# A change to a kernel

A Trainium2 kernel in raw Bass. Each change is traced through the code before it is run; then its result is given, and at the end why.

## The inputs

From the reference program:

~~~python
kernel_name = 'mk_prb_d1_jaxref_r8_bd8a87'
~~~

The reference program's inputs, by name, type and shape:

~~~text
L0_attn_x: float32 [8, 512, 128]
L0_attn_W1q: float32 [128, 128]
L0_attn_b1q: float32 [128]
L0_attn_W2q: float32 [128, 128]
L0_attn_b2q: float32 [128]
L0_attn_W1k: float32 [128, 128]
L0_attn_b1k: float32 [128]
L0_attn_W2k: float32 [128, 128]
L0_attn_b2k: float32 [128]
L0_attn_W1v: float32 [128, 128]
L0_attn_b1v: float32 [128]
L0_attn_W2v: float32 [128, 128]
L0_attn_b2v: float32 [128]
L0_attn_ln_w: float32 [128]
L0_attn_ln_b: float32 [128]
L0_ffn_Ws1: float32 [128, 512]
L0_ffn_bs1: float32 [512]
L0_ffn_Ws2: float32 [256, 128]
L0_ffn_bs2: float32 [128]
L0_ffn_We1: float32 [12, 128, 768]
L0_ffn_be1: float32 [12, 768]
L0_ffn_We2: float32 [12, 384, 128]
L0_ffn_be2: float32 [12, 128]
L0_ffn_Wr: float32 [128, 12]
L0_ffn_br: float32 [12]
~~~

## The kernel

This version passes the check below. Parts that the changes do not touch are left out, as marked.

~~~python
import concourse.bass as bass
from concourse import mybir
from contextlib import ExitStack
P = 128
BATCH, SEQ, D = 8, 512, 128
TOKENS = BATCH * SEQ
TPB = SEQ // P
TILES = TOKENS // P
E, TOP = 12, 2
HS, HR = 2 * D, 3 * D
CS, CR = HS // P, HR // P
SLOTS = 256
SUB = SLOTS // P
EXPERT_TILES = (TOP * TOKENS + E * (SLOTS - 1)) // SLOTS
LEAST_TILES = TOP * TOKENS // SLOTS
EMPTY_TILES = EXPERT_TILES - LEAST_TILES
REGION = TOKENS + SLOTS
SLOT_ROWS = (E + 1) * REGION
WIDE = D + 4
PADS = (E + EMPTY_TILES) * SLOTS
RESULT_ROWS = TOP * TOKENS + PADS
EPS = 1e-5
GUESS = float(0x5F3759DF)
ROOTS = 3
INV_SCALE = 1.0 / float(128 * 256) ** 0.5
INV_TAU = 1.0 / 1.5
EIGHT = 8
GROUPS = ((0, 1), (1, 1), (2, 2), (4, 2), (6, 2))
LAST = len(GROUPS) - 1
GT = 2 * TPB
# ... lines 31 to 37 stand in the diff
ROWS_AHEAD = 5
UP_BANKS = (4, 5, 6, 7)
AHEAD = 3
PAIRS = ((6, 7), (0, 1), (4, 5))
SETS = ((0, 1, 2, 3), (4, 5, 6, 7))
STATS_AT = {1: 7}
MOMENTS_AT = {0: 0, 3: 1}
SHIFT_AT = {2: 0, 8: 1}
NORMAL_FROM = 3
SCALE_AT = {NORMAL_FROM + (b + 1) * TPB: b for b in range(BATCH)}
# ... lines 48 to 59 stand in the diff
C_BEFORE = 0
C_BR = C_BEFORE + P
C_NO = C_BR + E
C_KEEP1 = C_NO + EG
C_KEEP2 = C_KEEP1 + E * (TPB + 1)
C_BASE = C_KEEP2 + E * (GT + 1)
C_ROUTE = C_BASE + EG
C_MASK = 0
C_TILE = C_MASK + P
# ... lines 69 to 72 left out
B_ALL = B_S1 + 2 * CS
# ... lines 74 to 82 left out
def block_kernel(nc, x, first_consts, route_consts, last_consts, bias_cols, bias_rows, w1, w2, ws1, ws2, expert1, expert2,
# ... lines 84 to 86 left out
    ALU, ACT, AX = mybir.AluOpType, mybir.ActivationFunctionType, mybir.AxisListType
    ds = bass.ds
    x_tiled = x.rearrange("b (t p) d -> p (b t) d", p=P)
    out_tiled = out.rearrange("b (t p) d -> p (b t) d", p=P)
# ... lines 91 to 96 left out
    with ctx:
# ... lines 98 to 101 left out
        def sems(*names):
            return [sem(n) for n in names]
        x_all = sb("x_all", [P, TILES, D])
# ... lines 105 to 111 left out
        y_in_sb = [home.rearrange("p (k t d) -> p k t d", k=TOP, d=D) for home in
# ... lines 113 to 120 left out
        ws2_sb = sb("ws2_sb", [P, CS, D])
        cst1, cst2, cst3 = sb("cst1", [P, C_FIRST]), sb("cst2", [P, C_ROUTE]), sb("cst3", [P, C_LAST])
        bcol, brow = sb("bcol", [P, B_ALL]), sb("brow", [P, R_ALL])
        ident, wr_sb = cst1[:, C_ID:C_ID + P], cst1[:, C_WR:C_WR + E]
        br, expert_no = cst2[:, C_BR:C_BR + E], cst2[:, C_NO:C_NO + EG]
        keep = [cst2[:, C_KEEP1:C_KEEP2], cst2[:, C_KEEP2:C_BASE]]
        base = cst2[:, C_BASE:C_BASE + EG]
        mask, tile_no = cst3[:, C_MASK:C_MASK + P], cst3[:, C_TILE:C_TILE + EXPERT_TILES * E]
# ... lines 129 to 135 left out
        shared_act = sb("shared_act", [P, 2, CS, SEQ])
# ... lines 137 to 139 left out
        tiles_f, tile_end = sb("tiles_f", [P, E]), sb("tile_end", [P, E])
        cnt_i, tiles_i, pad_at = (sb(n, [P, E], i32) for n in ("cnt_i", "tiles_i", "pad_at"))
        owner_f, began_f = sb("owner_f", [P, EXPERT_TILES]), sb("began_f", [P, EXPERT_TILES])
        owner_at, start_at = sb("owner_at", [P, EXPERT_TILES], i32), sb("start_at", [P, EXPERT_TILES], i32)
        homes_i, landed = sb("homes_i", [P, ROW_RING], i32), sb("landed", [P, ROW_RING], i32)
# ... lines 145 to 155 left out
        ended, since = (e1_sb[n][:, 0:EXPERT_TILES * E] for n in (1, 2))
        e2_sb = [sb(f"down{k}", [P, W_ALL]) for k in range(WEIGHT_RING)]
        e1_hi, e1_lo = ([xT[:, u * W_UP:(u + 1) * W_UP] for u in range(2)] for xT in (xT_hi, xT_lo))
        xsT_hi, xsT_lo = ([parts[:, u * SLOTS:(u + 1) * SLOTS] for u in range(2)] for parts in (parts_hi, parts_lo))
        xs_sb = [room[1][:, u * SUB * WIDE:(u + 1) * SUB * WIDE].rearrange("p (s w) -> p s w", s=SUB) for u in range(ROW_RING)]
        eact = room[0][:, 0:2 * CR * SLOTS].rearrange("p (u c s) -> p u c s", u=2, c=CR)
        egate = gate_sb[:, :, :].rearrange("p a (b s) -> p (a b) s", s=SLOTS)
        ys_sb = h_sb[:, :, :].rearrange("p a (u s d) -> p (a u) s d", s=SUB, d=D)
        bank = [ctx.enter_context(nc.psum_tensor(f"bank{i}", [P, 512], fp32)) for i in range(8)]
        first_in, route_in, last_in, cols_in, rows_in, w1_in, w2_in, shared_in = sems(
            "first_in", "route_in", "last_in", "cols_in", "rows_in", "w1_in", "w2_in", "shared_in")
        x_in = [sem(f"x_in{g}") for g in range(len(GROUPS))]
        a_two = [sem(f"a_two{g}") for g in range(len(GROUPS))]
        set_up, numbered, cast, w1_high, w1_low, ws1_high, ws1_low, q_bias, ln_bias = sems(
            "set_up", "numbered", "cast", "w1_high", "w1_low", "ws1_high", "ws1_low", "q_bias", "ln_bias")
        a_stat, a_step, a_var, a_rstd, a_shift = sems("a_stat", "a_step", "a_var", "a_rstd", "a_shift")
# ... lines 172 to 179 stand in the diff
        x_add = sem("x_add")
        c_d, c_k, c_s, c_mask, c_key, c_sum, c_state, c_o, c_out, c_stat, c_step, c_var, c_root, c_shift, c_on, c_w = sems(
            "c_d", "c_k", "c_s", "c_mask", "c_key", "c_sum", "c_state", "c_o", "c_out", "c_stat", "c_step", "c_var", "c_root", "c_shift", "c_on", "c_w")
        e_x = [sem(f"e_x{u}") for u in range(ROW_RING)]
        e_s = [sem(f"e_s{u}") for u in range(ROW_RING)]
        e_w1, e_w2 = ([sem(f"{n}{k}") for k in range(WEIGHT_RING)] for n in ("e_w1", "e_w2"))
        e_tr, e_xhi, e_whi, e_lo = sems("e_tr", "e_xhi", "e_whi", "e_lo")
        e_up, e_gate, e_act, e_y, e_bias, e_yev = sems("e_up", "e_gate", "e_act", "e_y", "e_bias", "e_yev")
        f_pool, stored = sems("f_pool", "stored")
# ... lines 189 to 194 stand in the diff
        def ready(g):
            return GROUPS[g][0] + GROUPS[g][1]
        def shared_banks(b, c):
            if b < AHEAD - 1:
                return bank[4 + c], bank[c]
            if b == AHEAD - 1:
                return bank[4 + 2 * c], bank[5 + 2 * c]
            if (b, c) == (AHEAD, 0):
                return bank[0], bank[1]
            return bank[4 + c], bank[6 + c]
        def down_bank(b):
# ... lines 206 to 211 stand in the diff
            return 16 * SUB * (j // ROW_RING + 1)
        def evacuated(m):
            return 2 * (m // 3) + m % 3 + 1
        own_scores = [s_all[:, u, 0:SEQ] for u in range(2)]
        keys_by_token = [s_all[:, u, SEQ:SEQ + (TPB - 1) * P] for u in range(2)]
        state = [s_all[:, u, SEQ + (TPB - 1) * P:SEQ + 2 * (TPB - 1) * P] for u in range(2)]
        block = ctx.enter_context(nc.Block())
        @block.sync
        def _(sp):
            def load_x(g):
                sp.dma_start(x_all[:, tiles_of(g), :], x_tiled[:, tiles_of(g), :]).then_inc(x_in[g], 16)
            load_x(0)
            sp.dma_start(cst1[:, :], first_consts).then_inc(first_in, 16)
            load_x(1)
            sp.dma_start(w1_sb[:, :, :], w1.rearrange("n p d -> p n d")).then_inc(w1_in, 16)
            load_x(2)
            sp.dma_start(cst2[:, :], route_consts).then_inc(route_in, 16)
            sp.dma_start(bcol[:, :], bias_cols).then_inc(cols_in, 16)
            sp.dma_start(w2_sb[:, :, :], w2.rearrange("n p d -> p n d")).then_inc(w2_in, 16)
            load_x(3)
            sp.dma_start(brow[:, :], bias_rows).then_inc(rows_in, 16)
            load_x(4)
            def copy_rows(g):
                sp.wait_ge(a_xn, ready(g))
                sp.wait_ge(a_xn_act, ready(g))
                sp.dma_start(wide[1][:, tiles_of(g), 0:D], xn[:, tiles_of(g), :]).then_inc(a_two[g], 16)
            copy_rows(0)
            copy_rows(1)
            sp.dma_start(ws1_sb[:, :], ws1).then_inc(shared_in, 16)
            sp.dma_start(ws2_sb[:, :, :], ws2.rearrange("(c p) d -> p c d", p=P)).then_inc(shared_in, 16)
            copy_rows(2)
            sp.dma_start(cst3[:, :], last_consts).then_inc(last_in, 16)
            copy_rows(3)
            sp.dma_start(slot_x[E * REGION:E * REGION + EMPTY_TILES * SLOTS, :], pads[E * SLOTS:PADS, :]).then_inc(padded, 16)
            copy_rows(4)
            def load_weights(j):
                k = j % WEIGHT_RING
                rows = ds(sp.value_load(owner_at[0:1, j:j + 1], min_val=0, max_val=(E - 1) * P), P)
                if j >= WEIGHT_RING:
                    sp.wait_ge(e_yev, SUB * (j - WEIGHT_RING + 1))
                sp.dma_start(e1_sb[k][:, :], expert1_rows[rows, :]).then_inc(e_w1[k], 16)
                sp.dma_start(e2_sb[k][:, :], expert2_rows[rows, :]).then_inc(e_w2[k], 16)
            def load_rows(j):
                rows = ds(sp.value_load(start_at[0:1, j:j + 1], min_val=0, max_val=SLOT_ROWS - SLOTS), SLOTS)
                if j >= ROW_RING:
# ... lines 257 to 266 stand in the diff
                sp.wait_ge(pushed[g], 16 * TOP * TPB * GROUPS[g][1])
            for j in range(ROWS_AHEAD):
                load_rows(j)
            for j in range(EXPERT_TILES):
                if j + ROWS_AHEAD < EXPERT_TILES:
                    load_rows(j + ROWS_AHEAD)
                if j + WEIGHT_RING < EXPERT_TILES:
                    load_weights(j + WEIGHT_RING)
            counts = [sp.value_load(landed[0:1, at:at + 1], min_val=16 * SUB * (LEAST_TILES // ROW_RING),
                                    max_val=16 * SUB * ((EXPERT_TILES + ROW_RING - 1) // ROW_RING)) for at in range(ROW_RING)]
            for u in range(ROW_RING):
                sp.wait_ge(e_s[u], counts[ROW_RING - 1 - u])
            for b in LOADS:
                sp.dma_start(y_in_sb[b], result_tiled[:, :, b * TPB:(b + 1) * TPB, :]).then_inc(y_in[b], 16)
            for b in STORES:
                if b in SUMMED:
                    sp.wait_ge(x_add, SUMMED[b])
# ... lines 284 to 292 stand in the diff
            nc.gpsimd.memset(ones16[:, :], 1.0).then_inc(set_up, 1)
            nc.gpsimd.memset(zeros16[:, :], 0.0).then_inc(set_up, 1)
            nc.gpsimd.memset(ones_e[:, :], 1.0).then_inc(set_up, 1)
            nc.gpsimd.memset(marks[0][:, :, :], 0.0).then_inc(set_up, 1)
            for k in range(TOP):
                nc.gpsimd.iota(wide[k][:, :, D:WIDE].bitcast(u32), [[1, TILES], [0, WIDE - D]], base=k * TOKENS,
# ... lines 299 to 304 left out
            def push(g, k):
                pool.wait_ge(r_slot, g + 1)
                pool.wait_ge(a_xn, ready(g))
                pool.wait_ge(a_xn_act, ready(g))
                pool.wait_ge(r_weight, TOP * (g + 1))
# ... lines 310 to 314 left out
            def scatter_rows(j):
                for s in range(SUB):
                    pool.wait_ge(e_yev, SUB * j + s + 1)
# ... lines 318 to 327 left out
            pool.wait_ge(numbered, TOP)
# ... lines 329 to 336 left out
            def add_experts(n, b):
                pool.wait_ge(x_add, EARLIER)
                pool.wait_ge(y_in[b], 16)
                for k in range(TOP):
                    if k:
                        pool.wait_ge(f_pool, TOP * n + k)
                    nc.gpsimd.tensor_tensor(batch(x_all, b), batch(x_all, b), y_in_sb[b][:, k, :, :], ALU.add).then_inc(f_pool, 1)
# ... lines 344 to 346 left out
        def _(act):
            act.wait_ge(set_up, 5)
            nc.scalar.activation(table_in[:, :], half_neg[:, 0:1], ACT.Gelu)
            def a_normal(b):
                act.wait_ge(a_shift, [b < f + n for f, n in GROUPS].index(True) + 1)
                for t in range(b * TPB + 2, (b + 1) * TPB):
                    last = nc.scalar.activation(xn[:, t, :], x_all[:, t, :], ACT.Identity, bias=shift[:, t:t + 1],
                                                scale=rstd[:, t:t + 1])
                last.then_inc(a_xn_act, 1)
# ... lines 356 to 377 left out
            def lean_of(g):
                at = tiles_of(g)
                act.wait_ge(r_gap, g + 1)
                nc.scalar.activation(lean[:, at], gap[:, at], ACT.Tanh, scale=0.5 * INV_TAU).then_inc(r_lean, 1)
            act.wait_ge(w1_in, 16)
            nc.scalar.activation(w1_hi[:, :, :], w1_sb[:, :, :], ACT.Copy).then_inc(w1_high, 1)
            a_normal(0)
            a_out(0)
            a_normal(1)
            act.wait_ge(cols_in, 16)
            nc.scalar.mul(qbias[:, :], bcol[:, B_2:B_2 + 1], INV_SCALE).then_inc(q_bias, 1)
            act.wait_ge(q_bias, 1)
            gelu(0)
            a_out(1)
            for m in range(ITEMS):
# ... lines 393 to 398 stand in the diff
                    lean_of(0)
                    a_normal(2)
                if n < 2:
                    evac(m)
                if n == 1 and b + 2 < BATCH:
                    a_out(b + 2)
                if m in LEAN_AT:
                    lean_of(LEAN_AT[m])
                if n == 2 and b + 3 < BATCH:
                    a_normal(b + 3)
# ... lines 409 to 411 left out
            def shared_gate(b, c):
                n = CS * b + c
                act.wait_ge(d_g, n + 1)
                if b:
                    act.wait_ge(d_act, n - CS + 1)
                nc.scalar.activation(gate_sb[:, c, :], shared_banks(b, c)[0][:, :], ACT.Gelu,
                                     bias=bcol[:, B_S1 + CS + c:B_S1 + CS + c + 1]).then_inc(d_gate, 1)
            def keys_out(b, at):
# ... lines 420 to 422 left out
                nc.scalar.activation(keys_by_token[b % 2], bank[at][:, 0:(TPB - 1) * P], ACT.Copy).then_inc(c_key, 1)
            def attention_out(b, at):
                act.wait_ge(c_o, b + 1)
                nc.scalar.activation(batch(o_all, b), bank[at][:, :].rearrange("p (t d) -> p t d", d=D), ACT.Copy).then_inc(c_out, 1)
# ... lines 427 to 436 left out
            def weight_high(j):
                k = j % WEIGHT_RING
                act.wait_ge(e_w1[k], 16 * (j // WEIGHT_RING) + 16)
# ... lines 440 to 442 left out
            def rows_high(j):
                act.wait_ge(e_tr, j + 1)
                nc.scalar.activation(xsT_hi[j % 2], bank[2][:, 0:SLOTS], ACT.Copy).then_inc(e_xhi, 1)
            def expert_gate(j, c):
                m = CR * j + c
                if c == 0:
                    act.wait_ge(e_w2[j % WEIGHT_RING], 16 * (j // WEIGHT_RING) + 16)
                act.wait_ge(e_up, m + 1)
                if m == 0:
                    act.wait_ge(d_act, CS * AHEAD + 1)
                nc.scalar.activation(egate[:, m % 4, :], bank[UP_BANKS[m % 4]][:, 0:SLOTS], ACT.Gelu,
                                     bias=e2_sb[j % WEIGHT_RING][:, CR + c:CR + c + 1]).then_inc(e_gate, 1)
# ... lines 455 to 459 left out
            for b in range(BATCH):
                if b + 2 < BATCH:
                    keys_out(b + 2, PAIRS[(b + 2) % 3][1])
                if b == BATCH - 3:
                    act.wait_ge(d_a, CS * (AHEAD - 1))
# ... lines 465 to 494 left out
        def _(dve):
            steps = [0]
            def begun(ins):
                steps[0] += 1
                ins.then_inc(r_step, 1)
            def settle():
                dve.wait_ge(r_step, steps[0])
            def step(ins):
                begun(ins)
                settle()
# ... lines 505 to 521 left out
            def a_stats(g):
                at = tiles_of(g)
                dve.wait_ge(x_in[g], 16)
                for t in range(at.start, at.stop):
                    last = nc.vector.bn_stats(stats[:, t, :], x_all[:, t, :])
# ... lines 527 to 537 left out
            def a_normal(b):
                for t in range(b * TPB, b * TPB + 2):
                    last = nc.vector.tensor_scalar(xn[:, t, :], x_all[:, t, :], mean[:, t:t + 1], rstd[:, t:t + 1],
                                                   ALU.subtract, ALU.mult)
                last.then_inc(a_xn, 1)
            roots = [0]
            def rooting(ins):
                roots[0] += 1
                ins.then_inc(r_root, 1)
            def rooted():
                dve.wait_ge(r_root, roots[0])
# ... lines 549 to 568 left out
            def a_low(b):
                dve.wait_ge(a_hi, b + 1)
                at = slice(b * SEQ, (b + 1) * SEQ)
                nc.vector.tensor_tensor(xT_lo[:, at], xnT[b], xT_hi[:, at].bitcast(fp32), ALU.subtract).then_inc(a_lo, 1)
            def weights(g):
                at = tiles_of(g)
                dve.wait_ge(numbered, TOP)
                dve.wait_ge(r_lean, g + 1)
                for k in range(TOP):
                    nc.vector.tensor_scalar(wide[k][:, at, D + 1], lean[:, at], 0.5 if k else -0.5, 0.5, ALU.mult, ALU.add).then_inc(r_weight, 1)
            def values(b):
                m = 3 * b + 2
                dve.wait_ge(b_o, m + 1)
                nc.vector.tensor_tensor(batch(v_all, b), bank[2 + m % 2][:, :].rearrange("p (t d) -> p t d", d=D),
                                        over_tiles(brow[:, R_B2V:R_B2V + D]), ALU.add).then_inc(b_v, 1)
# ... lines 584 to 601 left out
            def best_values(g):
                q = Group(g)
                settle()
                for t in range(q.n):
                    last = nc.vector.max(q.best[:, t, :], q.lg[:, t * E:(t + 1) * E])
                begun(last)
            def best_places(g):
                q = Group(g)
                settle()
                for t in range(q.n):
                    last = nc.vector.max_index(q.best_at[:, t, :], q.best[:, t, :], q.lg[:, t * E:(t + 1) * E])
                begun(last)
            def chosen(g):
                q = Group(g)
                settle()
                for k in range(TOP):
                    last = nc.vector.tensor_tensor(q.et(q.choice[:, k, :]), q.expert_no, q.over_e(q.best_at[:, :, k]), ALU.is_equal)
                begun(last)
            def marked(g):
                q = Group(g)
                settle()
                begun(nc.vector.tensor_tensor(marks[g][:, :, 1:q.n + 1], q.et(q.choice[:, 0, :]), q.et(q.choice[:, 1, :]), ALU.add))
            def counted(g):
                q = Group(g)
                settle()
                nc.vector.tensor_tensor_scan(cum[g][:, :, :].rearrange("p e t -> p (e t)"), keep[GROUPS[g][1] - 1],
                                             marks[g][:, :, :].rearrange("p e t -> p (e t)"), 0.0, ALU.mult, ALU.add).then_inc(r_cum, 1)
                nc.vector.tensor_tensor(gap[:, q.at], q.best[:, :, 1], q.best[:, :, 0], ALU.subtract).then_inc(r_gap, 1)
            def carried(g):
                if g < LAST:
                    q = Group(g)
                    dve.wait_ge(r_cum, g + 1)
                    step(nc.vector.tensor_copy(marks[g + 1][:, :, 0], cum[g][:, :, q.n]))
            def choose(g):
                logits_out(g)
                best_values(g)
                best_places(g)
                chosen(g)
# ... lines 640 to 651 stand in the diff
                marked(g)
                root_step(other)
                counted(g)
                root_square(other)
                carried(g)
                root_slope(other)
                root_step(other)
                root_square(other)
                root_slope(other)
                root_step(other)
            def place(g):
                q = Group(g)
                dve.wait_ge(r_rank, g + 1)
                nc.vector.tensor_tensor(q.et(q.pos), q.et(q.bank[:, 0:E * q.n]), q.base, ALU.add).then_inc(r_pos, 1)
                dve.wait_ge(r_pos, g + 1)
                step(nc.vector.tensor_tensor(q.picked.rearrange("p (k n) -> p k n", k=TOP), q.choice,
                                             q.pos.unsqueeze(1).to_broadcast([P, TOP, E * q.n]), ALU.mult))
                step(nc.vector.tensor_reduce(slot_f[:, :, q.at], q.picked.rearrange("p (k e t) -> p k t e", k=TOP, t=q.n), AX.X, ALU.add))
                nc.vector.tensor_copy(slot[:, :, q.at], slot_f[:, :, q.at]).then_inc(r_slot, 1)
            def je(ap):
# ... lines 672 to 697 stand in the diff
                dve.wait_ge(d_a, n + 1)
                dve.wait_ge(d_gate, n + 1)
                if b >= 2 and c == 0:
                    dve.wait_ge(d_y, b - 1)
                nc.vector.scalar_tensor_tensor(shared_act[:, b % 2, c, :], shared_banks(b, c)[1][:, :], bcol[:, B_S1 + c:B_S1 + c + 1],
                                               gate_sb[:, c, :], ALU.add, ALU.mult).then_inc(d_act, 1)
            adds = [0]
            last_add = [0] * BATCH
            def added(b, ins):
                adds[0] += 1
                last_add[b] = adds[0]
                ins.then_inc(x_add, 1)
            def add_bias(b):
                dve.wait_ge(ln_bias, 1)
                dve.wait_ge(x_add, last_add[b])
                added(b, nc.vector.tensor_tensor(batch(x_all, b), batch(x_all, b), over_tiles(lnb_bs2), ALU.add))
            def add_shared(b):
                dve.wait_ge(d_y, b + 1)
                dve.wait_ge(x_add, last_add[b])
                added(b, nc.vector.tensor_tensor(batch(x_all, b), batch(x_all, b),
                                                 down_bank(b)[:, :].rearrange("p (t d) -> p t d", d=D), ALU.add))
            def scores_diag(b, at):
# ... lines 720 to 722 left out
                nc.vector.tensor_tensor(own_scores[b % 2].rearrange("p (t s) -> p t s", s=P),
                                        bank[at][:, :].rearrange("p (t s) -> p t s", s=P), over_tiles(mask), ALU.mult).then_inc(c_mask, 1)
            def states_out(b, at):
# ... lines 726 to 728 left out
                to = state[b % 2]
                nc.vector.tensor_copy(to[:, 0:P], bank[at][:, 0:P]).then_inc(c_sum, 1)
                dve.wait_ge(c_sum, 2 * b + 1)
                nc.vector.tensor_tensor(to[:, P:2 * P], bank[at][:, P:2 * P], to[:, 0:P], ALU.add).then_inc(c_sum, 1)
                dve.wait_ge(c_sum, 2 * b + 2)
                nc.vector.tensor_tensor(to[:, 2 * P:3 * P], bank[at][:, 2 * P:3 * P], to[:, P:2 * P], ALU.add).then_inc(c_state, 1)
            def attention_stats(b):
                dve.wait_ge(c_out, b + 1)
                for t in range(b * TPB, (b + 1) * TPB):
                    last = nc.vector.bn_stats(stats[:, t, :], o_all[:, t, :])
                last.then_inc(c_stat, 1)
# ... lines 740 to 742 left out
            def attention_shift(n):
                at = slice(SETS[n][0] * TPB, (SETS[n][-1] + 1) * TPB)
                dve.wait_ge(c_root, n + 1)
                nc.vector.scalar_tensor_tensor(shift[:, at], mean[:, at], -1.0, rstd[:, at], ALU.mult, ALU.mult).then_inc(c_shift, 1)
            def scale_attention(b):
                dve.wait_ge(c_on, TPB * (b + 1))
                nc.vector.tensor_tensor(batch(o_all, b), batch(o_all, b), over_tiles(brow[:, R_LNW:R_LNW + D]), ALU.mult).then_inc(c_w, 1)
            def add_attention(b):
                dve.wait_ge(c_w, b + 1)
                dve.wait_ge(x_add, last_add[b])
# ... lines 753 to 761 left out
            nc.vector.tensor_tensor(w1_lo[:, :, :], w1_sb[:, :, :], w1_hi[:, :, :].bitcast(fp32), ALU.subtract).then_inc(w1_low, 1)
            a_stats(2)
            a_low(0)
            a_shifts(1)
            a_normal(1)
# ... lines 767 to 773 left out
            best_places(0)
            variance(tiles_of(2), a_step, 2, a_var)
            chosen(0)
            marked(0)
            counted(0)
# ... lines 779 to 787 stand in the diff
            a_low(2)
            dve.wait_ge(rows_in, 16)
            values(0)
            choose_and_root(1, 3)
            a_shifts(3)
# ... lines 793 to 813 stand in the diff
            values(4)
            place(3)
            a_low(7)
            values(5)
            weights(3)
            dve.wait_ge(ws1_high, 1)
            nc.vector.tensor_tensor(ws1_lo[:, :], ws1_sb[:, :], ws1_hi[:, :].bitcast(fp32), ALU.subtract).then_inc(ws1_low, 1)
# ... lines 821 to 823 left out
            weights(4)
            values(7)
            dve.wait_ge(a_xn_act, BATCH)
            for b in range(AHEAD - 1):
                shared_product(b, 0)
                shared_product(b, 1)
# ... lines 830 to 839 stand in the diff
                dve.wait_ge(e_whi, j + 1)
                nc.vector.tensor_tensor(e1_lo[j % 2], e1_sb[j % WEIGHT_RING][:, :], e1_hi[j % 2].bitcast(fp32),
                                        ALU.subtract).then_inc(e_lo, 1)
            def rows_low(j):
                dve.wait_ge(e_xhi, j + 1)
                nc.vector.tensor_tensor(xsT_lo[j % 2], bank[2][:, 0:SLOTS], xsT_hi[j % 2].bitcast(fp32),
                                        ALU.subtract).then_inc(e_lo, 1)
            def expert_act(j, c):
                m = CR * j + c
                dve.wait_ge(e_gate, m + 1)
                nc.vector.scalar_tensor_tensor(eact[:, j % 2, c, :], bank[UP_BANKS[m % 4]][:, SLOTS:2 * SLOTS],
                                               e2_sb[j % WEIGHT_RING][:, c:c + 1],
                                               egate[:, m % 4, :], ALU.add, ALU.mult).then_inc(e_act, 1)
            def expert_rows(j):
                dve.wait_ge(e_y, j + 1)
                if j >= RESULT_RING:
                    dve.wait_ge(e_s[(j - RESULT_RING) % ROW_RING], rows_landed(j - RESULT_RING))
                nc.vector.tensor_tensor(ys_sb[:, j % RESULT_RING, :, :], bank[j % 2][:, 0:SUB * D].rearrange("p (s d) -> p s d", d=D),
                                        e2_sb[j % WEIGHT_RING][:, W_DBIAS:W_ALL].unsqueeze(1).to_broadcast([P, SUB, D]),
# ... lines 859 to 868 stand in the diff
                else:
                    shared_product(AHEAD - 1, 1)
            attention_stats(BATCH - 2)
            rows_low(0)
            shared_product(AHEAD, 0)
            for j in range(EXPERT_TILES):
# ... lines 875 to 885 left out
                if j == 0:
                    add_shared(AHEAD - 1)
# ... lines 888 to 896 left out
                    add_attention(ADD_AT[j])
                if j in BIAS_AT:
                    add_bias(BIAS_AT[j])
            expert_rows(EXPERT_TILES - 1)
            def add_choice(b, k):
# ... lines 902 to 920 stand in the diff
            def split_mm(dst, w_high, w_low, x_high, x_low):
                mm(dst, w_high, x_high, start=True, stop=False)
                mm(dst, w_high, x_low, start=False, stop=False)
                return mm(dst, w_low, x_high, start=False, stop=True)
            def warm():
                for _ in range(8):
                    mm(bank[7][:, 0:P], zeros16[:, :], zeros16[:, :], start=True, stop=True)
# ... lines 928 to 930 left out
            def transposes(b):
# ... lines 932 to 935 left out
                for t in range(TPB):
                    last = nc.tensor.transpose(bank[4 + b % 2][:, t * P:(t + 1) * P], xn[:, b * TPB + t, :], ident)
                last.then_inc(a_tr, 1)
            def logits(b):
                g = [b < f + n for f, n in GROUPS].index(True)
                pe.wait_ge(a_st, b + 1)
                if g >= 2:
                    pe.wait_ge(r_pos, g - 1)
                for t in range(TPB):
                    n = (b - GROUPS[g][0]) * TPB + t
                    last = mm(bank[6 + g % 2][:, n * E:(n + 1) * E], xnT[b][:, t * P:(t + 1) * P], wr_sb, start=True, stop=True)
                last.then_inc(a_lg, 1)
            def ranks(g):
                n = GROUPS[g][1] * TPB
                pe.wait_ge(r_cum, g + 1)
                to = bank[6 + g % 2]
                mm(to[:, 0:E * n], before16[:, :], marks[g][:, :, 1:n + 1], start=True, stop=False)
                last = mm(to[:, 0:E * n], ones16[:, :], cum[g][:, :, 0:n], start=False, stop=True)
                if g == LAST:
                    last = mm(to[:, EG:EG + E], ones16[:, :], cum[g][:, :, n], start=True, stop=True)
                last.then_inc(r_rank, 1)
            def hidden_high(m):
                b, n = m // 3, m % 3
                to, at = bank[m % 2][:, :], slice(b * SEQ, (b + 1) * SEQ)
# ... lines 960 to 965 left out
            def hidden_low(m):
                b, n = m // 3, m % 3
                to, at = bank[m % 2][:, :], slice(b * SEQ, (b + 1) * SEQ)
                if n == 0:
                    pe.wait_ge(a_lo, b + 1)
                mm(to, w1_hi[:, n, :], xT_lo[:, at], start=False, stop=True).then_inc(b_h, 1)
# ... lines 972 to 974 left out
            def second(m):
# ... lines 976 to 982 left out
                if n < 2:
                    mm(bank[2 + u][:, :], w2_sb[:, n, :], h_sb[:, u, :], start=True, stop=True).then_inc(b_o, 1)
                else:
                    for t in range(TPB):
                        last = mm(bank[2 + u][:, t * D:(t + 1) * D], h_sb[:, u, t * P:(t + 1) * P], w2_sb[:, n, :], start=True, stop=True)
                    last.then_inc(b_o, 1)
# ... lines 989 to 999 left out
            for m in range(ITEMS):
# ... lines 1001 to 1019 left out
                elif m == 22:
                    ranks(4)
            def shared_up(b, c):
                n = CS * b + c
                gate, to = shared_banks(b, c)
                at = slice(b * SEQ, (b + 1) * SEQ)
                if b and b != AHEAD - 1:
                    pe.wait_ge(d_gate, n - CS + 1)
                cols = slice(HS + c * P, HS + (c + 1) * P)
                split_mm(gate[:, :], ws1_hi[:, cols], ws1_lo[:, cols], xT_hi[:, at], xT_lo[:, at]).then_inc(d_g, 1)
                if b == AHEAD - 1:
                    pe.wait_ge(c_out, BATCH - 2 + c)
                elif (b, c) == (AHEAD, 0):
                    pe.wait_ge(c_out, BATCH)
                elif b:
                    pe.wait_ge(d_act, n - CS + 1)
# ... lines 1036 to 1043 stand in the diff
                    pe.wait_ge(b_v, BATCH)
                elif b < AHEAD - 1:
                    pe.wait_ge(x_add, b - 1)
                elif b < AHEAD + 1:
# ... lines 1048 to 1062 stand in the diff
            def diag(b, at):
                for i in range(TPB):
                    last = mm(bank[at][:, i * P:(i + 1) * P], tile(kT_all, b, i), tile(qT_all, b, i), start=True, stop=True)
                last.then_inc(c_d, 1)
            def keys(b, at):
                if b >= 3:
                    pe.wait_ge(c_out, b - 2)
                for i in range(TPB - 1):
                    last = nc.tensor.transpose(bank[at][:, i * P:(i + 1) * P], tile(kT_all, b, i), ident)
                last.then_inc(c_k, 1)
            def states(b, at):
                pe.wait_ge(c_key, b + 1)
                pe.wait_ge(c_mask, b + 1)
                for i in range(TPB - 1):
                    last = mm(bank[at][:, i * P:(i + 1) * P], keys_by_token[b % 2][:, i * P:(i + 1) * P], v_all[:, b * TPB + i, :],
                              start=True, stop=True)
                last.then_inc(c_s, 1)
            def attend(b, at):
                pe.wait_ge(c_state, b + 1)
                for i in range(TPB):
                    to = bank[at][:, i * D:(i + 1) * D]
                    last = mm(to, own_scores[b % 2][:, i * P:(i + 1) * P], v_all[:, b * TPB + i, :], start=True, stop=(i == 0))
                    if i:
                        last = mm(to, tile(qT_all, b, i), state[b % 2][:, (i - 1) * P:i * P], start=False, stop=True)
                last.then_inc(c_o, 1)
            pe.wait_ge(ws1_low, 1)
            pe.wait_ge(a_hi, BATCH)
            for b in range(AHEAD - 1):
                for c in range(CS):
# ... lines 1092 to 1098 stand in the diff
            diag(1, 0)
            keys(1, 1)
            def slot_transposes(j):
                pe.wait_ge(e_x[j % ROW_RING], 16 * (j // ROW_RING) + 16)
                for s in range(SUB):
                    last = nc.tensor.transpose(bank[2][:, s * P:(s + 1) * P], xs_sb[j % ROW_RING][:, s, 0:D], ident)
                last.then_inc(e_tr, 1)
            def expert_up(j, c):
# ... lines 1107 to 1111 left out
                to = bank[UP_BANKS[m % 4]]
                at = slice((2 * c + 1) * P, (2 * c + 2) * P)
                split_mm(to[:, 0:SLOTS], e1_hi[u][:, at], e1_lo[u][:, at], xsT_hi[u], xsT_lo[u])
                at = slice(2 * c * P, (2 * c + 1) * P)
                split_mm(to[:, SLOTS:2 * SLOTS], e1_hi[u][:, at], e1_lo[u][:, at], xsT_hi[u], xsT_lo[u]).then_inc(e_up, 1)
            def expert_down(j, c):
                u = j % 2
                pe.wait_ge(e_act, CR * j + c + 1)
                if c == 0 and j == 0:
                    pe.wait_ge(d_gate, CS * AHEAD + 1)
                elif c == 0 and j == 1:
                    pe.wait_ge(d_act, CS * AHEAD + 1)
                if c == 0 and j >= 2:
                    pe.wait_ge(e_bias, j - 1)
                for s in range(SUB):
                    last = mm(bank[u][:, s * D:(s + 1) * D], eact[:, u, c, s * P:(s + 1) * P],
                              e2_sb[j % WEIGHT_RING][:, W_DOWN + c * D:W_DOWN + (c + 1) * D],
                              start=(c == 0 and s == 0), stop=(c == CR - 1 and s == SUB - 1))
                if c == CR - 1:
                    last.then_inc(e_y, 1)
# ... lines 1132 to 1165 left out
def kernel(**inputs):
# ... lines 1167 to 1179 left out
    last = np.concatenate([(col >= row).astype(np.float32), over_rows(np.repeat(np.arange(EXPERT_TILES), E))], axis=1)
# ... lines 1181 to 1201 left out
~~~

## The check

Each version is built for the chip and then run in the instruction-level simulator with its race detector on. The run must end, and the outputs must be finite and agree with the reference within bounds. A version can fail by a data race, a semaphore race, a deadlock, NaN or inf, wrong values, a read of memory that it has not written, or a refusal by the build. The simulator fills memory that was never written with NaN and refuses most reads of bytes that still belong to an earlier tile.

## Change 1, to the kernel above

~~~diff
--- before.py
+++ after.py
@@ -31,7 +31,7 @@
 EG = E * GT
 ITEMS = 3 * BATCH
 WARM = 80
-LEAN_AT = {5: 1, 11: 2, 16: 3, 22: 4}
+LEAN_AT = {5: 1, 16: 3, 22: 4}
 WEIGHT_RING = 5
 ROW_RING = 8
 RESULT_RING = 4
@@ -48,12 +48,12 @@
 ADD_AT = {j + 1: b for j, b in SCALE_AT.items()}
 BIAS_AT = {j + 2: b for j, b in SCALE_AT.items()}
 EARLIER = AHEAD + 2 * BATCH
-SUMMED = {2: EARLIER + 2, 3: EARLIER + 5, 4: EARLIER + 8, 5: EARLIER + 11, 6: EARLIER + 14, 7: EARLIER + 15}
-DOWN_FREE = {5: EARLIER + 5, 6: EARLIER + 8, 7: EARLIER + 11}
+SUMMED = {2: EARLIER + 2, 3: EARLIER + 5, 4: EARLIER + 8, 5: EARLIER + 12, 6: EARLIER + 16}
+HALF_SUMMED = (EARLIER + 17, EARLIER + 18)
+DOWN_FREE = {5: EARLIER + 5, 6: EARLIER + 8, 7: EARLIER + 12}
 POOL_SUMS = (0, 1)
-PE_SUM = 7
-LOADS = (2, 3, 0, 4, 1, 5, 7, 6)
-STORES = (2, 3, 4, 0, 5, 1, 6, 7)
+LOADS = (2, 3, 0, 4, 1, 5, 6, 7)
+STORES = (2, 3, 4, 0, 5, 1, 6)
 C_ID = 0
 C_WR = C_ID + P
 C_FIRST = C_WR + E
@@ -172,8 +172,8 @@
         a_xn, a_xn_act, a_tr, a_st, a_hi, a_lo, a_lg = sems(
             "a_xn", "a_xn_act", "a_tr", "a_st", "a_hi", "a_lo", "a_lg")
         b_h, b_gelu, b_o, b_evac, b_v = sems("b_h", "b_gelu", "b_o", "b_evac", "b_v")
-        r_step, r_root, r_cum, r_rank, r_pos, r_slot, r_start, r_gap, r_lean, r_weight = sems(
-            "r_step", "r_root", "r_cum", "r_rank", "r_pos", "r_slot", "r_start", "r_gap", "r_lean", "r_weight")
+        r_step, r_root, r_cum, r_rank, r_counted, r_pos, r_slot, r_start, r_gap, r_lean, r_weight = sems(
+            "r_step", "r_root", "r_cum", "r_rank", "r_counted", "r_pos", "r_slot", "r_start", "r_gap", "r_lean", "r_weight")
         pushed = [sem(f"pushed{g}") for g in range(len(GROUPS))]
         padded = sem("padded")
         d_g, d_a, d_gate, d_act, d_y = sems("d_g", "d_a", "d_gate", "d_act", "d_y")
@@ -189,6 +189,8 @@
         y_in = [sem(f"y_in{b}") for b in range(BATCH)]
         def batch(ap, b):
             return ap[:, b * TPB:(b + 1) * TPB, :]
+        def half(ap, n):
+            return ap[:, n * TPB // 2:(n + 1) * TPB // 2, :]
         def tiles_of(g):
             b, n = GROUPS[g]
             return slice(b * TPB, (b + n) * TPB)
@@ -206,6 +208,8 @@
             if b < AHEAD - 1:
                 return bank[2 + b % 2]
             return bank[3 - max(0, b - AHEAD) % 2]
+        def last_bank(n):
+            return (down_bank(BATCH - 1), bank[1])[n]
         def over_tiles(ap):
             return ap.unsqueeze(1).to_broadcast([P, TPB, D])
         def rows_landed(j):
@@ -257,10 +261,12 @@
                     sp.wait_ge(e_s[j % ROW_RING], rows_landed(j - ROW_RING))
                 sp.dma_start(xs_sb[j % ROW_RING], slot_x[rows, :].rearrange("(p s) w -> p s w", s=SUB)).then_inc(e_x[j % ROW_RING], 16)
             sp.wait_ge(r_start, 1)
+            load_weights(0)
+            load_weights(1)
             for e in range(E):
                 rows = ds(sp.value_load(pad_at[0:1, e:e + 1], min_val=0, max_val=E * REGION - SLOTS), SLOTS)
                 sp.dma_start(slot_x[rows, :], pads[e * SLOTS:(e + 1) * SLOTS, :]).then_inc(padded, 16)
-            for j in range(WEIGHT_RING):
+            for j in range(2, WEIGHT_RING):
                 load_weights(j)
             sp.wait_ge(padded, 16 * (E + 1))
             for g in range(len(GROUPS)):
@@ -284,9 +290,12 @@
                 else:
                     sp.wait_ge(f_pool, TOP * (POOL_SUMS.index(b) + 1))
                 sp.dma_start(batch(out_tiled, b), batch(x_all, b)).then_inc(stored, 16)
+            for n in range(2):
+                sp.wait_ge(x_add, HALF_SUMMED[n])
+                sp.dma_start(half(batch(out_tiled, BATCH - 1), n), half(batch(x_all, BATCH - 1), n)).then_inc(stored, 16)
             for j in range(EXPERT_TILES - ROW_RING, EXPERT_TILES):
                 sp.wait_ge(e_s[j % ROW_RING], rows_landed(j))
-            sp.wait_ge(stored, 16 * BATCH)
+            sp.wait_ge(stored, 16 * (BATCH + 1))
         @block.gpsimd
         def _(pool):
             nc.gpsimd.memset(half_neg[:, :], -0.5).then_inc(set_up, 1)
@@ -393,6 +402,8 @@
                 b, n = m // 3, m % 3
                 if n < 2:
                     gelu(m + 1)
+                if m == 10:
+                    lean_of(2)
                 if n == 1 and m + 2 < ITEMS:
                     gelu(m + 2)
                 if m == 0:
@@ -640,12 +651,14 @@
                 marked(g)
                 counted(g)
                 carried(g)
-            def choose_and_root(g, other):
+            def choose_and_root(g, other, between=None):
                 logits_out(g)
                 root_half(other)
                 best_values(g)
                 root_guess(other)
                 best_places(g)
+                if between is not None:
+                    a_low(between)
                 root_square(other)
                 chosen(g)
                 root_slope(other)
@@ -672,26 +685,36 @@
                 return ap.rearrange("p (j e) -> p j e", e=E)
             def over_j(ap):
                 return ap.unsqueeze(1).to_broadcast([P, EXPERT_TILES, E])
-            def assign():
+            def count_tiles():
                 counts = bank[6 + LAST % 2][:, EG:EG + E]
                 dve.wait_ge(r_rank, LAST + 1)
                 dve.wait_ge(last_in, 16)
-                step(nc.vector.tensor_tensor(pad_at[:, :], counts, base.rearrange("p (e t) -> p e t", t=GT)[:, :, 0], ALU.add))
-                step(nc.vector.tensor_scalar(cnt_i[:, :], counts, float(SLOTS - 1), None, ALU.add))
+                nc.vector.tensor_tensor(pad_at[:, :], counts, base.rearrange("p (e t) -> p e t", t=GT)[:, :, 0], ALU.add).then_inc(r_counted, 1)
+                nc.vector.tensor_scalar(cnt_i[:, :], counts, float(SLOTS - 1), None, ALU.add).then_inc(r_counted, 1)
+                dve.wait_ge(r_counted, 2)
                 step(nc.vector.tensor_scalar(tiles_i[:, :], cnt_i[:, :], SLOTS.bit_length() - 1, None, ALU.arith_shift_right))
                 step(nc.vector.tensor_copy(tiles_f[:, :], tiles_i[:, :]))
                 step(nc.vector.tensor_tensor_scan(tile_end[:, :], ones_e[:, :], tiles_f[:, :], 0.0, ALU.mult, ALU.add))
-                step(nc.vector.tensor_tensor(je(ended), over_j(tile_end[:, :]), je(tile_no), ALU.is_le))
-                step(nc.vector.tensor_reduce(owner_f[:, :], je(ended), AX.X, ALU.add))
-            def assign_rows():
-                step(nc.vector.tensor_tensor(je(since), je(ended), over_j(tiles_f[:, :]), ALU.mult))
-                step(nc.vector.tensor_reduce(began_f[:, :], je(since), AX.X, ALU.add))
-                step(nc.vector.tensor_tensor(began_f[:, :], je(tile_no)[:, :, 0], began_f[:, :], ALU.subtract))
-                step(nc.vector.scalar_tensor_tensor(began_f[:, :], owner_f[:, :], float(REGION // SLOTS), began_f[:, :], ALU.mult, ALU.add))
-                step(nc.vector.tensor_scalar(start_at[:, :], began_f[:, :], float(SLOTS), None, ALU.mult))
+            def ended_regions():
+                settle()
+                begun(nc.vector.tensor_tensor(je(ended), over_j(tile_end[:, :]), je(tile_no), ALU.is_le))
+            def owners():
+                settle()
+                begun(nc.vector.tensor_reduce(owner_f[:, :], je(ended), AX.X, ALU.add))
+            def ended_tiles():
+                settle()
+                begun(nc.vector.tensor_tensor(je(since), je(ended), over_j(tiles_f[:, :]), ALU.mult))
+            def begins():
+                settle()
+                begun(nc.vector.tensor_reduce(began_f[:, :], je(since), AX.X, ALU.add))
+            def starts():
+                settle()
+                nc.vector.tensor_tensor(began_f[:, :], je(tile_no)[:, :, 0], began_f[:, :], ALU.subtract)
                 step(nc.vector.tensor_scalar(homes_i[:, :], je(tile_no)[:, 0:ROW_RING, 0], tile_end[:, E - 1:E], None, ALU.add))
+                nc.vector.scalar_tensor_tensor(began_f[:, :], owner_f[:, :], float(REGION // SLOTS), began_f[:, :], ALU.mult, ALU.add)
                 step(nc.vector.tensor_scalar(homes_i[:, :], homes_i[:, :], ROW_RING.bit_length() - 1, None, ALU.arith_shift_right))
-                step(nc.vector.tensor_scalar(landed[:, :], homes_i[:, :], float(16 * SUB), None, ALU.mult))
+                nc.vector.tensor_scalar(start_at[:, :], began_f[:, :], float(SLOTS), None, ALU.mult)
+                nc.vector.tensor_scalar(landed[:, :], homes_i[:, :], float(16 * SUB), None, ALU.mult)
                 nc.vector.tensor_scalar(owner_at[:, :], owner_f[:, :], float(E - 1), float(P), ALU.min, ALU.mult).then_inc(r_start, 1)
             def shared_product(b, c):
                 n = CS * b + c
@@ -779,9 +802,9 @@
             carried(0)
             a_low(1)
             a_shifts(2)
-            a_normal(2)
             place(0)
             weights(0)
+            a_normal(2)
             a_stats(3)
             a_normal(3)
             a_moments(3)
@@ -793,21 +816,20 @@
             a_normal(4)
             a_normal(5)
             place(1)
+            weights(1)
             a_low(3)
             values(1)
-            weights(1)
             a_stats(4)
             a_moments(4)
-            choose_and_root(2, 4)
-            a_low(4)
+            choose_and_root(2, 4, between=4)
             values(2)
             place(2)
+            weights(2)
             a_shifts(4)
             a_normal(6)
             a_normal(7)
             a_low(5)
             values(3)
-            weights(2)
             nc.vector.tensor_tensor(lnb_bs2, lnb_bs2, brow[:, R_BS2:R_BS2 + D], ALU.add).then_inc(ln_bias, 1)
             choose(3)
             a_low(6)
@@ -830,10 +852,10 @@
                 if b:
                     add_shared(b - 1)
                 if b == 0:
-                    assign()
-                elif b == 1:
-                    assign_rows()
+                    count_tiles()
+                    ended_regions()
             scores_diag(0, 6)
+            owners()
             add_shared(AHEAD - 2)
             scores_diag(1, 0)
             def weight_low(j):
@@ -859,10 +881,16 @@
                                         ALU.add).then_inc(e_bias, 1)
             for b in range(BATCH):
                 states_out(b, PAIRS[b % 3][0])
+                if b == 0:
+                    ended_tiles()
+                elif b == 1:
+                    starts()
                 if 0 < b < BATCH - 1:
                     attention_stats(b - 1)
                 if b + 2 < BATCH:
                     scores_diag(b + 2, PAIRS[(b + 2) % 3][0])
+                    if b == 0:
+                        begins()
                 elif b == BATCH - 2:
                     weight_low(0)
                     shared_product(AHEAD - 1, 0)
@@ -902,19 +930,29 @@
                 dve.wait_ge(y_in[b], 16)
                 dve.wait_ge(x_add, last_add[b])
                 added(b, nc.vector.tensor_tensor(batch(x_all, b), batch(x_all, b), y_in_sb[b][:, k, :, :], ALU.add))
+            def add_last(n):
+                dve.wait_ge(d_y, BATCH + n)
+                dve.wait_ge(x_add, last_add[BATCH - 1])
+                to = half(batch(x_all, BATCH - 1), n)
+                added(BATCH - 1, nc.vector.tensor_tensor(to, to, half(last_bank(n)[:, :].rearrange("p (t d) -> p t d", d=D), n), ALU.add))
             add_choice(2, 0)
             shared_product(AHEAD, 1)
             add_choice(2, 1)
-            for b in range(AHEAD + 1, BATCH):
+            for b in range(AHEAD + 1, BATCH - 1):
                 shared_product(b, 0)
                 shared_product(b, 1)
-                if b < BATCH - 1:
-                    add_choice(b - 1, 0)
-                    add_choice(b - 1, 1)
+                add_choice(b - 1, 0)
+                add_choice(b - 1, 1)
                 add_shared(b - 1)
-            add_choice(6, 0)
-            add_choice(6, 1)
-            add_shared(7)
+                if b > AHEAD + 1:
+                    add_choice(6, b - AHEAD - 2)
+            shared_product(BATCH - 1, 0)
+            add_choice(BATCH - 1, 0)
+            shared_product(BATCH - 1, 1)
+            add_choice(BATCH - 1, 1)
+            add_shared(BATCH - 2)
+            add_last(0)
+            add_last(1)
         @block.tensor
         def _(pe):
             mm = nc.tensor.matmul
@@ -1036,8 +1074,7 @@
                 cols = slice(c * P, (c + 1) * P)
                 split_mm(to[:, :], ws1_hi[:, cols], ws1_lo[:, cols], xT_hi[:, at], xT_lo[:, at]).then_inc(d_a, 1)
             def shared_down(b):
-                if b != PE_SUM:
-                    pe.wait_ge(d_act, CS * (b + 1))
+                pe.wait_ge(d_act, CS * (b + 1))
                 if b == 0:
                     pe.wait_ge(b_evac, 2 * BATCH)
                 elif b == 1:
@@ -1048,15 +1085,13 @@
                     pe.wait_ge(x_add, b)
                 elif b > AHEAD + 1:
                     pe.wait_ge(x_add, DOWN_FREE[b])
-                if b == PE_SUM:
-                    pe.wait_ge(y_in[b], 16)
-                    for k in range(TOP):
-                        mm(down_bank(b)[:, :], ident, y_in_sb[b][:, k, :, :].rearrange("p t d -> p (t d)"), start=(k == 0), stop=False)
-                    pe.wait_ge(d_act, CS * (b + 1))
                 for t in range(TPB):
+                    to = last_bank(2 * t // TPB) if b == BATCH - 1 else down_bank(b)
                     for c in range(CS):
-                        last = mm(down_bank(b)[:, t * D:(t + 1) * D], shared_act[:, b % 2, c, t * P:(t + 1) * P], ws2_sb[:, c, :],
-                                  start=(c == 0 and b != PE_SUM), stop=(c == CS - 1 and (b != PE_SUM or t == TPB - 1)))
+                        last = mm(to[:, t * D:(t + 1) * D], shared_act[:, b % 2, c, t * P:(t + 1) * P], ws2_sb[:, c, :],
+                                  start=(c == 0), stop=(c == CS - 1))
+                    if b == BATCH - 1 and t == TPB // 2 - 1:
+                        last.then_inc(d_y, 1)
                 last.then_inc(d_y, 1)
             def tile(ap, b, i):
                 return ap[:, b * SEQ + i * P:b * SEQ + (i + 1) * P]
@@ -1092,7 +1127,7 @@
                     shared_up(b, c)
                 if b:
                     shared_down(b - 1)
-            pe.wait_ge(r_start, 1)
+            pe.wait_ge(r_counted, 2)
             diag(0, 6)
             keys(0, 7)
             shared_down(AHEAD - 2)
~~~

### Trace

1. The diff, hunk by hunk.
- `LEAN_AT` loses 11:2.
- `SUMMED`, `DOWN_FREE`, `LOADS` and `STORES` are renumbered, `HALF_SUMMED` is new, and `PE_SUM` goes.
- `r_counted` is new. `half` and `last_bank` are new; `last_bank(1)` is bank 1.
- SP loads weights 0 and 1 before the pad copies, and stores batch 7 in halves.
- ACT calls `lean_of(2)` at m == 10.
- `choose_and_root` may place an `a_low` inside.
- `assign` and `assign_rows` become `count_tiles`, `ended_regions`, `owners`, `ended_tiles`, `begins`, `starts`.
- DVE moves `a_normal(2)`, `weights(1)`, `a_low(4)` and `weights(2)`.
- The DVE tail is reordered and gains `add_last`.
- PE `shared_down` loses the identity sum and splits batch 7. PE waits on `r_counted` instead of `r_start`.

2. Count `x_add`. EARLIER = 3 + 16 = 19: three shared adds, eight attention adds, eight bias adds.
- Batch 2's choices make 20 and 21; `SUMMED[2]` = 21.
- b=4: 22, 23, then `add_shared(3)` = 24.
- b=5: 25, 26, `add_shared(4)` = 27, `add_choice(6, 0)` = 28.
- b=6: 29, 30, `add_shared(5)` = 31, `add_choice(6, 1)` = 32.
- Tail: batch 7's choices 33 and 34, `add_shared(6)` = 35, then 36 and 37.
- The table says 24, 27, 31, 35, then 36 and 37. All agree, and every batch from 2 to 7 receives two choices and one shared sum.

3. Are the down banks free? `down_bank(5)` and `down_bank(3)` are bank 3, and value 24 covers the read of batch 3. Batches 6 and 4 share bank 2, with value 27. Batch 7 follows 5 in bank 3, with value 31. Each is exactly the freeing add.

4. Bank 1 for the second half: who used it last? EXPERT_TILES = 11252 // 256 = 43, so tile 41 wrote bank 1 and `expert_rows(41)` read it. PE now waits `d_act` 16 before any batch 7 matmul. That increment comes from `shared_product(7, 1)`, behind all `expert_rows` on the FIFO DVE queue. The late shared products use banks 4 to 7. No reader of bank 1 remains.

5. Batch 7 geometry. `2 * t // TPB` gives 0, 0, 1, 1, so tiles 0 and 1 go to bank 3 and tiles 2 and 3 to bank 1. `half` selects 0:2 and 2:4 of the matching views. `d_y` is 7 after batch 6, 8 after t=1, 9 at the end; `add_last(n)` waits 8 + n. DVE reads bank 3 while PE writes bank 1, so no collision in one bank. Each `start` clears bits only after the preceding tile's group in that bank is complete. `stored` receives 7 + 2 = 9 increments of 16, and the wait is 16 * 9. The first store covers only the half that `add_last(1)` does not write.

6. Can the tail deadlock? `shared_product(7, 0)` waits `d_y` 6, from `shared_down(5)`, which needs `x_add` 24. `shared_down(6)` needs 27 and `shared_down(7)` needs 31, all emitted before `shared_product(7, 0)`. `y_in[6]` and `y_in[7]` come from loads with no waits between them, so their swapped order guards nothing and blocks nothing. `shared_up` needs only gate and act counts. No cycle appears; the PE tail loop is left out.

7. Assignment. `pad_at` and `cnt_i` each add one to `r_counted`; DVE waits 2 before reading `cnt_i`. PE's `diag(0, 6)` overwrites bank 6, from which counts are read: the same wait of 2 closes it, and earlier DVE reads of banks 6 and 7 precede it in the queue. The place where `place(4)` is called is left out.

8. `starts`: is an unsignalled write to `began_f` read too early? The VectorE page says adjacent dependent operations with no semaphore can read stale data. Here a signalled `homes_i` operation follows the write, and `step` waits for it; DVE is strict FIFO, so that completion covers the earlier one. The next `began_f` write is covered by the `step` of the shift. `start_at` and `landed` then read settled values. `owner_at` increments `r_start` last, behind both.

9. The split pieces: `owners` settles `ended`, `ended_tiles` settles `owner_f`, `begins` settles `since`, `starts` settles `began_f`. Order in the loop is `ended_tiles`, `begins` (both b=0), `starts` (b=1). `ended` and `since` live in `e1_sb[1]` and `e1_sb[2]`; SP overwrites them only after `r_start`, behind the last read. `r_start` now follows `states_out(1)`. PE no longer waits on it, so `diag`, `keys` and the first states proceed without weights. ACT's place for `weight_high(0)` is left out, though the printed b=0 work is only `keys_out(2)`.

10. `lean_of(2)` at m == 10 precedes `gelu(12)`, `evac(10)` and `a_out(5)`. It needs `r_gap` 3, after `a_low(4)` inside the choice. That wants `a_hi` 5, from `a_out(4)` at m=7: already issued. `logits_out(2)` wants batch 3's logits. Could PE need `gelu(12)` first? Before the change, `a_low(4)` came after this choice, and `hidden_low(12)` waits `a_lo` 5, so those logits must precede `hidden_low(12)`. They depend on nothing ACT now holds back.

11. `weights(2)` waits for `r_lean` 3 before `a_normal(6)`. Could PE want `transposes(6)` before ACT reaches m=10? ACT's own `a_normal(6)` runs at m=11, so PE cannot have needed it earlier. `gelu(11)` needs `a_lo` 4, given by `a_low(3)`. A second product in bank 2 after m=8 needs `values(2)`, still ahead of `weights(2)`.

12. `weights(1)` before `a_low(3)`: ACT's `lean_of(1)` at m=5 needs up to `gelu(6)`, hence `a_lo` 3, given by `a_low(2)`. `values(0)` has freed bank 2 for m=4. Fine.

13. `a_normal(2)` behind `place(0)` is less visible. `place(0)` needs `ranks(0)`; if PE had `transposes(2)` ahead of it, the engines would hang. ACT's half of batch 2 comes after `gelu(1)` and `lean_of(0)`, so `transposes(2)` already sits behind `hidden_low(1)`. The position of `ranks(0)` is left out. `weights(0)` itself needs only `gelu(1)` and `r_gap` 1.

14. Weighing. The counts, banks and settles agree, and no printed line shows a fault. The riskiest new access is PE's write to bank 1 in `shared_down(7)`, closed by `pe.wait_ge(d_act, CS * (b + 1))`. The remaining doubt is a hang around `place(0)`, whose PE lines are unseen. The forecast is a pass.

Verdict before the run: it passes the check (chance of passing: 83 in 100).

### Result

The version passed the check. It also gave the right result on a Trainium2 chip.

## Why change 1 passed

A near version failed with a data race:

~~~text
PsumBankConflict: PSUM bank conflict (core 0): DVE READ(bank3) and the earlier PE WRITE(bank3) both use PSUM bank 3, partitions 0-31, and nothing orders them: the earlier instruction is PE instruction #1697 and engine DVE is only synchronized with PE instructions through #1693.
Prior Instruction I-6970 :  PE Matmult out=[dt.float32@bank3_set+384:[[512, 128], [1, 128]]] in=[dt.float32@ws2_sb_set+128:[[256, 128], [1, 128]], dt.float32@shared_act_set+1920:[[2048, 128], [1, 128]]] start_tensor_calc=False stop_tensor_calc=True tile_size=(128, 128) tile_position=(0, 0)  update:S[d_y]++1
[cut]
~~~

From that version to this one:

~~~diff
--- before.py
+++ after.py
@@ -209,4 +209,6 @@
                 return bank[2 + b % 2]
             return bank[3 - max(0, b - AHEAD) % 2]
+        def last_bank(n):
+            return (down_bank(BATCH - 1), bank[1])[n]
         def over_tiles(ap):
             return ap.unsqueeze(1).to_broadcast([P, TPB, D])
@@ -933,5 +935,5 @@
                 dve.wait_ge(x_add, last_add[BATCH - 1])
                 to = half(batch(x_all, BATCH - 1), n)
-                added(BATCH - 1, nc.vector.tensor_tensor(to, to, half(down_bank(BATCH - 1)[:, :].rearrange("p (t d) -> p t d", d=D), n), ALU.add))
+                added(BATCH - 1, nc.vector.tensor_tensor(to, to, half(last_bank(n)[:, :].rearrange("p (t d) -> p t d", d=D), n), ALU.add))
             add_choice(2, 0)
             shared_product(AHEAD, 1)
@@ -1085,6 +1087,7 @@
                     pe.wait_ge(x_add, DOWN_FREE[b])
                 for t in range(TPB):
+                    to = last_bank(2 * t // TPB) if b == BATCH - 1 else down_bank(b)
                     for c in range(CS):
-                        last = mm(down_bank(b)[:, t * D:(t + 1) * D], shared_act[:, b % 2, c, t * P:(t + 1) * P], ws2_sb[:, c, :],
+                        last = mm(to[:, t * D:(t + 1) * D], shared_act[:, b % 2, c, t * P:(t + 1) * P], ws2_sb[:, c, :],
                                   start=(c == 0), stop=(c == CS - 1))
                     if b == BATCH - 1 and t == TPB // 2 - 1:
~~~

The easiest place to break is batch 7's split down product. PE increments `d_y` after t=1, which lets `add_last(0)` read while PE still computes t=2 and t=3. The rule, from the PSUM skill page and the message alike, is that two engines may not use one bank and quadrant unordered; the page adds that this holds even at disjoint columns.

The line that keeps it right is `to = last_bank(2 * t // TPB) if b == BATCH - 1 else down_bank(b)`. Tiles 0 and 1 go to bank 3, tiles 2 and 3 to bank 1, and `add_last(n)` reads `last_bank(n)`. It waits `d_y` 8 for bank 3 and 9 for bank 1.

The near version kept both halves in `down_bank(BATCH - 1)`, bank 3. Its message fits: PE #1697 writes `bank3_set+384` from `shared_act_set+1920` (slot 1, c=1, t=3) and increments `d_y`. DVE was ordered only through #1693. Four matmuls earlier is t=1, c=1, the one that raises `d_y` to 8. The reader is likely `add_last(0)`, since the message does not name the DVE instruction.

Bank 1 is free by then. `pe.wait_ge(d_act, CS * (b + 1))` waits for 16, and `shared_product(7, 1)` follows every `expert_rows` on DVE's FIFO queue.

The trace in hindsight. The forecast was right. Step 5 decided it: bank 3 then bank 1, waits 8 and 9; step 4 shows bank 1 free. Step 14 ranks the bank 1 write as riskiest, while the near run broke on the bank 3 overlap that step 5 had closed.

Step 13 is false in "`weights(0)` itself needs only gelu(1) and `r_gap` 1": the code also has `dve.wait_ge(numbered, TOP)`, a wait for 2. Step 4 is too wide in "before any batch 7 matmul": the wait for 16 stands before the matmuls of `shared_down(7)` only, and the matmuls of `shared_up(7, c)` must come earlier, since `shared_product(7, 1)` waits for them; they write banks 4 to 7, so bank 1 is still safe.

Steps 6, 7, 9 and 13 leave parts on omitted lines, and steps 10, 11 and 13 infer PE's order from other waits. The pass settles that this program does not hang, the `place(0)` doubt of step 13 included. The chip gave the right result in its own run.

To carry over. When a PSUM result is split so that VectorE reads the first half while TensorE still writes the second, check that the halves lie in different banks, or at least different quadrants, and that the last reader of the newly used bank is ordered before the write.
